# A change to a kernel

A Trainium2 kernel in raw Bass. Each change is traced through the code before it is run; then its result is given, and at the end why.

## The inputs

From the reference program:

~~~python
kernel_name = 'mk_macaron_d1_jaxref_r8_6294f9'
~~~

The reference program's inputs, by name, type and shape:

~~~text
L0_attn_u: float32 [2, 1024, 512]
L0_attn_Lambda_ri: float32 [64, 2]
L0_attn_p_ri: float32 [64, 2]
L0_attn_q_ri: float32 [64, 2]
L0_attn_Vc_ri: float32 [64, 64, 2]
L0_attn_Ct_ri: float32 [1, 64, 2]
L0_attn_Bp: float32 [64, 1]
L0_attn_D: float32 [1]
L0_attn_log_step: float32 [1]
L0_ffn_gate_q: int32 [1376, 512]
L0_ffn_gate_scale: float32 [1376]
L0_ffn_gate_A: float32 [512, 32]
L0_ffn_gate_B: float32 [32, 1376]
L0_ffn_up_q: int32 [1376, 512]
L0_ffn_up_scale: float32 [1376]
L0_ffn_up_A: float32 [512, 32]
L0_ffn_up_B: float32 [32, 1376]
L0_ffn_down_q: int32 [512, 1376]
L0_ffn_down_scale: float32 [512]
L0_ffn_down_A: float32 [1376, 32]
L0_ffn_down_B: float32 [32, 512]
~~~

## The kernel

This version passes the check below. Parts that the changes do not touch are left out, as marked.

~~~python
from contextlib import ExitStack
import concourse.bass as bass
from concourse import mybir
ALU = mybir.AluOpType
ACT = mybir.ActivationFunctionType
F32, F16, I32 = mybir.dt.float32, mybir.dt.float16, mybir.dt.int32
P = 128
Q_ZERO, Q_STEP, LR_SCALE, EPS = 7.5, 0.005, 0.02, 1e-5
Z_SCALE = 2.0 ** 11
A_SCALE = B_SCALE = 2.0 ** 8
P_SCALE = 2.0 ** 4
H_SCALE = 2.0 ** 2
CHUNKS = [(0, 2), (2, 5), (5, 8), (8, 11)]
def s4_macaron(nc, x_d, state_d, step_d, gq_d, uq_d, dq_d, scales_d, ds_d, a_d, b_d, da_d, db_d,
               omega_d, opk_d, tab_d, out_d):
    T, H = x_d.shape
    I = gq_d.shape[1]
    R = b_d.shape[0] // 4
    NS = state_d.shape[0]
    KH = H // P
    M = -(-I // P)
    LAST = I - (M - 1) * P
    SUBS = T // P
    TILES = T // 512
    TS = 4
    L = H
    rows = [P] * (M - 1) + [LAST]
    EVEN, ODD = (M + 1) // 2, M // 2
    x_v = x_d.rearrange("(s p) h -> p s h", p=P)
    out_v = out_d.rearrange("(s p) h -> p s h", p=P)
    def uses(n, m):
        return n * (EVEN if m % 2 == 0 else ODD) + m // 2
    with ExitStack() as ctx:
        def sb(name, shape, dt=F32):
            return ctx.enter_context(nc.sbuf_tensor(name, shape, dt))
        def sem(name):
            return ctx.enter_context(nc.semaphore(name))
        bank = [ctx.enter_context(nc.psum_tensor(f"bank{i}", [P, 512], F32)) for i in range(8)]
        X = sb("X", [P, SUBS, H])
        gq_raw = sb("gq_raw", [P, KH, I], I32)
        uq_raw = sb("uq_raw", [P, KH, I], I32)
        DQ = (M + 1) // 2
# ... lines 43 to 54 left out
        PT = sb("PT", [P, 2, 512], F16)
# ... lines 56 to 60 left out
        rstd = sb("rstd", [P, TS, 1])
        minus_half = sb("minus_half", [P, SUBS])
        c_stats = sb("c_stats", [P, 6])
        c_meanvar = sb("c_meanvar", [P, 2])
        c_nmean = sb("c_nmean", [P, SUBS])
        c_bias = sb("c_bias", [P, SUBS])
        c_veps = sb("c_veps", [P, SUBS])
        c_rstd = sb("c_rstd", [P, SUBS])
        zs = sb("zs", [P, 2, H])
        z16 = sb("z16", [P, TS, 2, H], F16)
# ... lines 71 to 94 left out
        def parts(tensor, shapes, start=0):
            names = "pabc"[:len(tensor.shape)]
            flat = tensor[tuple(slice(start if i == 1 else 0, d) for i, d in enumerate(tensor.shape))]
            if len(tensor.shape) > 2:
                flat = flat.rearrange(f"{' '.join(names)} -> p ({' '.join(names[1:])})")
# ... lines 100 to 152 left out
        s_inverse = sem("s4_inverses_ready")
        s_bmm = sem("s4_b_mm")
        s_exp = sem("s4_step_exp")
        s_res = sem("s4_resolvents_ready")
        s_cauchy = sem("s4_cauchy_mm")
        s_phase = sem("s4_phase_ready")
        s_toep = sem("s4_toeplitz_mm")
        s_tcopy = sem("s4_toeplitz_copied")
        s_masked = sem("s4_toeplitz_masked")
        s_max = sem("s4_toeplitz_max")
        s_maxmm = sem("s4_max_everywhere")
        s_split = sem("s4_toeplitz_split")
        class Ffn:
            def __init__(self):
                def s(what):
                    return sem(f"ffn_{what}")
                def two(what):
                    return [s(f"{what}_{b}") for b in range(2)]
                self.agg, self.var, self.rstd = s("ln_aggregated"), s("ln_var"), s("ln_rstd")
                self.zs, self.zhi, self.z16 = s("zs"), s("z_hi"), s("z16")
                self.tp0, self.xT0 = s("first_x_transposed"), s("first_xT_ready")
                self.xT = [s(f"xT_sub{j}_ready") for j in range(4)]
                self.p_mm, self.p_hi, self.p_stack = s("p_mm"), s("p_hi"), s("p_stack")
                self.p_t0, self.PT0 = s("first_p_transposed"), s("first_PT_ready")
                self.PT = two("PT_ready")
                self.pd_mm, self.pd_hi, self.pd_out = s("pd_mm"), s("pd_hi"), s("pd_ready")
                self.g_mm, self.gl_mm, self.u_mm, self.ul_mm = s("g_mm"), s("gl_mm"), s("u_mm"), s("ul_mm")
                self.tg, self.tu, self.g, self.u = two("tg"), two("tu"), two("g"), two("u")
                self.silu, self.h, self.hhi, self.hlo = two("silu"), two("h"), two("hhi"), two("hlo")
                self.d_mm, self.d_read = two("d_mm"), two("d_read")
                self.dl_mm, self.dsum, self.x_out = s("dl_mm"), s("dsum"), s("x_updated")
        f = Ffn()
        c_agg, c_var, c_rs, c_nb = (sem("conv_aggregated"), sem("conv_var"), sem("conv_rstd"),
                                    sem("conv_bias"))
        c_zs, c_zhi, c_z16 = sem("conv_zs"), sem("conv_z_hi"), sem("conv_z16")
        c_zT = [sem(f"conv_zT_{j}_ready") for j in range(TS)]
        c_mm = [sem(f"conv_mm_{b}") for b in range(2)]
        c_out = [sem(f"conv_out_{b}") for b in range(2)]
        LN_STEP = {TS + 2 * q: q for q in range(TS)}
        P_STEP = {2 * TS + 2 * q: q for q in range(TS)}
        def after(eng, semaphore, count):
            if not isinstance(count, int) or count > 0:
                eng.wait_ge(semaphore, count)
        block = ctx.enter_context(nc.Block())
        def at(s):
            return X[:, bass.ds(s, 1), :].rearrange("p a h -> p (a h)")
        @block.sync
        def _(sp):
            for j in range(TS):
                sp.dma_start(X[:, j, :], x_v[:, j, :]).then_inc(s_x[j], 16)
            gq_v = gq_d.rearrange("(k p) i -> p k i", p=P)
            uq_v = uq_d.rearrange("(k p) i -> p k i", p=P)
            for c, (m0, m1) in enumerate(CHUNKS):
                cols = slice(m0 * P, min(m1 * P, I))
                sp.dma_start(gq_raw[:, :, cols], gq_v[:, :, cols]).then_inc(s_q[c], 16)
                sp.dma_start(uq_raw[:, :, cols], uq_v[:, :, cols]).then_inc(s_q[c], 16)
                if c == 0:
                    for g in range(2):
                        sp.dma_start(b_raw[:, g, :], b_d[:, g, :]).then_inc(s_lrb[g], 16)
            sp.dma_start(X[:, TS:2 * TS, :], x_v[:, TS:2 * TS, :]).then_inc(s_xrest[0], 16)
            sp.dma_start(dq_raw[:, :, :],
                         dq_d[0:DQ * P, :].rearrange("(m p) h -> p m h", p=P)).then_inc(s_dq[0], 16)
            sp.dma_start(da_raw, da_d).then_inc(s_lrd, 16)
            sp.dma_start(db_raw, db_d).then_inc(s_lrd, 16)
            sp.dma_start(d_scale[:, :], ds_d.partition_broadcast(P)).then_inc(s_lrd, 16)
            sp.dma_start(state[:, :], state_d).then_inc(s_kin, 16)
            sp.dma_start(omega_im[:, :], omega_d[2, :].partition_broadcast(NS)).then_inc(s_kin, 16)
            sp.dma_start(opk[:, :, :], opk_d).then_inc(s_kin, 16)
            sp.dma_start(X[:, 2 * TS:SUBS, :], x_v[:, 2 * TS:SUBS, :]).then_inc(s_xrest[1], 16)
            sp.wait_ge(s_dcast, DQ)
            sp.dma_start(dq_raw[:, 0:M - 1 - DQ, :],
                         dq_d[DQ * P:(M - 1) * P, :].rearrange("(m p) h -> p m h", p=P)).then_inc(s_dq[1], 16)
            sp.dma_start(dq_raw[0:LAST, M - 1 - DQ, :], dq_d[(M - 1) * P:I, :]).then_inc(s_dq[1], 16)
            sp.wait_ge(s_gcast, len(CHUNKS))
            sp.dma_start(tab, tab_d.rearrange("c (k p) m -> p c k m", p=P)).then_inc(s_tab, 16)
            sp.dma_start(omega_re, omega_d[0:2, :].partition_broadcast(NS)).then_inc(s_tab, 16)
            def transpose(n, what, j):
                cols = slice(j * P, (j + 1) * P)
                if what == "x":
                    sp.wait_ge(f.z16, n * TS + j + 1)
                    sp.sem_inc(s_released, 1)
                    sp.dma_start(xT[:, :, :, cols].rearrange("p a k t -> p (a k) t"),
                                 z16[:, j, :, :].rearrange("p a h -> p (a h)"), transpose=True)\
                        .then_inc(f.xT[j], 16)
                else:
                    sp.wait_ge(f.p_stack, n * TS + j + 1)
                    sp.sem_inc(s_released, 1)
                    sp.dma_start(PT[:, :, cols], p_stack[:, j % 2, :, :, :].rearrange("p g a r -> p (g a r)"),
                                 transpose=True).then_inc(f.PT[j % 2], 16)
            def transposes(n):
                sp.wait_ge(f.ul_mm, n * M)
                for what, j in ("x", 0), ("x", 1), ("x", 2), ("p", 0), ("x", 3), ("p", 1), ("p", 2), ("p", 3):
                    transpose(n, what, j)
            def conv_transposes(i):
                sp.wait_ge(c_z16, i + 1)
                if i >= TS:
                    sp.wait_ge(c_mm[i % 2], (i - TS) // 2 + 1)
                sp.dma_start(czT[:, i % TS, :, :, :].rearrange("p a k t -> p (a k) t"),
                             cz16[:, i % TS, :, :].rearrange("p a h -> p (a h)"), transpose=True)\
                    .then_inc(c_zT[i % TS], 16)
            with sp.Fori(1, TILES) as n:
                transposes(n)
            for i in range(TS):
                conv_transposes(i)
            for i in range(SUBS):
                if i + TS < SUBS:
                    conv_transposes(i + TS)
                if i - 1 in LN_STEP:
                    transpose(TILES, "x", LN_STEP[i - 1])
                if i in P_STEP:
                    transpose(TILES, "p", P_STEP[i])
            with sp.Fori(TILES + 1, 2 * TILES) as n:
                transposes(n)
            with sp.Fori(0, SUBS) as s:
                sp.wait_ge(f.x_out, s + (SUBS + 1))
                sp.dma_start(out_v[:, bass.ds(s, 1), :], X[:, bass.ds(s, 1), :]).then_inc(s_out, 16)
            sp.wait_ge(s_out, 16 * SUBS)
        @block.gpsimd
        def _(pool):
            pool.memset(minus_half[:, :], -0.5).then_inc(s_const, 1)
            pool.memset(ones[:, :], 1.0).then_inc(s_const, 1)
            pool.memset(ident[:, :], 0.0).then_inc(s_const, 1)
            pool.memset(ident16[:, :], 0.0).then_inc(s_const, 1)
            pool.wait_ge(s_const, 4)
            for m in (ident, ident16):
                pool.affine_select(out=m[:, :], in_=m[:, :], compare_op=ALU.not_equal, fill=1.0, base=0,
                                   pattern=[[-1, P]], channel_multiplier=1).then_inc(s_ident, 1)
            def ln_rstd(k, b):
                after(pool, f.zs, k - TS + 1)
                pool.wait_ge(f.var, k + 1)
                pool.tensor_tensor(rstd[:, b, :], veps[:, b, :], minus_half[:, 0:1], ALU.pow)\
                    .then_inc(f.rstd, 1)
            def cast_gate(c):
                cols = slice(CHUNKS[c][0] * P, min(CHUNKS[c][1] * P, I))
                pool.wait_ge(s_q[c], 32)
                pool.tensor_scalar(gw[:, :, cols], gq_raw[:, :, cols], -Q_ZERO, 1.0, ALU.add, ALU.mult)\
                    .then_inc(s_gcast, 1)
            def tile_rstds(n, subs=range(TS)):
                for j in subs:
                    ln_rstd(n * TS + j, j)
            steps = [0]
            def link(ins):
                steps[0] += 1
                ins.then_inc(s_kp, 1)
                pool.wait_ge(s_kp, steps[0])
            def s4_norms_real():
                pool.wait_ge(s_kin, 48)
                pool.wait_ge(s_exp, 1)
                pool.wait_ge(s_tab, 32)
                pool.tensor_scalar(nlam[:, :], lam, -1.0, None, ALU.mult)
                link(pool.tensor_scalar(a_step[:, 1:2], a_step[:, 0:1], 2.0, None, ALU.mult))
                link(pool.tensor_tensor(a_step[:, 2:3], nlam[:, 0:1], a_step[:, 1:2], ALU.subtract))
                pool.tensor_scalar(den[:, 0, :], omega_re[:, 0, :], a_step[:, 1:2], None, ALU.mult)
                pool.tensor_scalar(dsq[:, 0, :], omega_re[:, 1, :], nlam[:, 0:1], None, ALU.mult)
                link(pool.tensor_scalar(dsq[:, 1, :], omega_im[:, :], lam[:, 1:2], None, ALU.mult))
                link(pool.tensor_tensor(den[:, 0, :], den[:, 0, :], dsq[:, 0, :], ALU.add))
                link(pool.tensor_tensor(den[:, 0, :], den[:, 0, :], dsq[:, 1, :], ALU.add))
            def s4_norms_imag():
                pool.tensor_scalar(den[:, 1, :], omega_im[:, :], a_step[:, 2:3], None, ALU.mult)
                link(pool.tensor_scalar(dsq[:, 1, :], omega_re[:, 1, :], nlam[:, 1:2], None, ALU.mult))
                link(pool.tensor_tensor(den[:, 1, :], den[:, 1, :], dsq[:, 1, :], ALU.add))
                pool.tensor_tensor(dsq[:, 0, :], den[:, 0, :], den[:, 0, :], ALU.mult)
                link(pool.tensor_tensor(dsq[:, 1, :], den[:, 1, :], den[:, 1, :], ALU.mult))
                pool.tensor_tensor(dsq[:, 0, :], dsq[:, 0, :], dsq[:, 1, :], ALU.add).then_inc(s_den, 1)
            tile_rstds(0)
            for c in range(len(CHUNKS)):
                cast_gate(c)
            for m in range(M):
                if m in (0, DQ):
                    pool.wait_ge(s_dq[m // DQ], 16 if m == 0 else 32)
                pool.tensor_scalar(dw[0:rows[m], m, :], dq_raw[0:rows[m], m % DQ, :], -Q_ZERO, 1.0,
                                   ALU.add, ALU.mult).then_inc(s_dcast, 1)
            tile_rstds(1, range(0, 3))
            s4_norms_real()
            tile_rstds(1, range(3, TS))
            s4_norms_imag()
            with pool.Fori(2, TILES) as n:
                tile_rstds(n)
            def conv_rstds(c, subs):
                pool.wait_ge(c_var, subs.stop)
                pool.tensor_tensor(c_rstd[:, subs], c_veps[:, subs], minus_half[:, subs], ALU.pow)\
                    .then_inc(c_rs, 1)
                pool.wait_ge(c_rs, c + 1)
                pool.tensor_tensor(c_bias[:, subs], c_nmean[:, subs], c_rstd[:, subs], ALU.mult)\
                    .then_inc(c_nb, 1)
            def conv_low(i):
                b, j = i % 2, i % TS
                pool.wait_ge(c_zhi, i + 1)
                pool.tensor_tensor(cz16[:, j, 1, :], czs[:, b, :], cz16[:, j, 0, :], ALU.subtract)\
                    .then_inc(c_z16, 1)
            conv_rstds(0, slice(0, SUBS - TS))
            pool.wait_ge(s_tcopy, 1)
            pool.affine_select(out=toep[:, 0:P], in_=toep[:, 0:P], compare_op=ALU.is_ge, fill=0.0, base=0,
                               pattern=[[1, P]], channel_multiplier=-1).then_inc(s_masked, 1)
            conv_rstds(1, slice(SUBS - TS, SUBS))
            for i in range(TS, SUBS):
                conv_low(i)
                if i - TS in LN_STEP:
                    q = LN_STEP[i - TS]
                    ln_rstd(SUBS + q, q)
            with pool.Fori(TILES + 1, 2 * TILES) as n:
                tile_rstds(n)
        @block.scalar
        def _(act):
            act.dma_start(step_in[:, :], step_d.partition_broadcast(P)).then_inc(s_step_in, 16)
            act.dma_start(a_raw, a_d.rearrange("(k p) r -> p k r", p=P)).then_inc(s_lr, 16)
            act.dma_start(scales[:, :, :], scales_d).then_inc(s_scale_in, 16)
            act.wait_ge(s_step_in, 16)
            nc.scalar.activation(a_step[:, 0:1], step_in[0:NS, 0:1], ACT.Exp, scale=-1.0).then_inc(s_exp, 1)
            def p_high(n, j):
                act.wait_ge(f.p_mm, n * TS + j + 1)
                if isinstance(n, int) and n * TS + j < TS + 2:
                    after(act, f.p_t0, n * TS + j - 1)
                else:
                    act.wait_ge(f.PT[j % 2], (n - 1) * 32 + j // 2 * 16)
                for slot, part in ((0, 0), (3, 0), (2, 1)):
                    last = nc.scalar.activation(
                        p_stack[:, j % 2, :, slot, :],
                        bank[1][:, part * 2 * R:(part + 1) * 2 * R].rearrange("p (g r) -> p g r", g=2),
                        ACT.Copy, scale=P_SCALE / (Z_SCALE * A_SCALE))
                last.then_inc(f.p_hi, 1)
            def p_out(j):
                act.wait_ge(f.p_t0, j + 1)
                nc.scalar.activation(PT[:, :, j * P:(j + 1) * P],
                                     bank[7][:, 0:P].bitcast(F16).rearrange("p (a t) -> p a t", a=2),
                                     ACT.Copy).then_inc(f.PT0, 1)
            def pd_high(n):
                act.wait_ge(f.pd_mm, n + 1)
                after(act, f.dl_mm, n * TS)
                nc.scalar.activation(PdT[:, :], bank[0][:, :], ACT.Copy,
                                     scale=1.0 / (H_SCALE * A_SCALE)).then_inc(f.pd_hi, 1)
            def x_out(j, k, bank_t):
                act.wait_ge(f.tp0, k + 1)
                nc.scalar.activation(xT[:, :, :, j * P:(j + 1) * P],
                                     bank[bank_t][:, :].bitcast(F16).rearrange("p (a k t) -> p a k t", a=2, k=KH),
                                     ACT.Copy).then_inc(f.xT0, 1)
            def scaled(out, in_, g, m):
                return nc.scalar.activation(out, in_, ACT.Copy, scale=scales[0:rows[m], g, m:m + 1])
            def h_high(n, m):
                b, r = m % 2, rows[m]
                act.wait_ge(f.h[b], uses(n, m) + 1)
                nc.scalar.activation(hT[0:r, m, 0, :], h32[0:r, b, :], ACT.Copy, scale=H_SCALE)\
                    .then_inc(f.hhi[b], 1)
            def tile(n, more, s4=False):
                for m in range(M):
                    b, r, k = m % 2, rows[m], uses(n, m)
                    if isinstance(n, int) and n == 0 and m in (1, 3):
                        cast_up(2 + m // 2)
                    act.wait_ge(f.g_mm, n * M + m + 1)
                    after(act, f.g[b], k)
                    scaled(tg[0:r, b, :], bank[0][0:r, :], 0, m).then_inc(f.tg[b], 1)
                    if m:
                        h_high(n, m - 1)
                    act.wait_ge(f.u_mm, n * M + m + 1)
                    after(act, f.u[b], k)
                    scaled(tu[0:r, b, :], bank[1][0:r, :], 1, m).then_inc(f.tu[b], 1)
                    act.wait_ge(f.g[b], k + 1)
                    after(act, f.h[b], k)
                    nc.scalar.activation(silu[0:r, b, :], g32[0:r, b, :], ACT.Silu).then_inc(f.silu[b], 1)
                h_high(n, M - 1)
                pd_high(n)
                if more:
                    for j in range(TS):
                        p_high(n + 1, j)
                if s4:
                    act.wait_ge(s_toep, 1)
                    nc.scalar.activation(toep[:, :], bank[2][:, :], ACT.Copy).then_inc(s_tcopy, 1)
                    for i in range(TS):
                        conv_norm(i)
            def conv_norm(i):
                b, j = i % 2, i % TS
                act.wait_ge(c_nb, 1 + i // (SUBS - TS))
                after(act, c_z16, i - 1)
                nc.scalar.activation(czs[:, b, :], X[:, i, :], ACT.Identity, bias=c_bias[:, i:i + 1],
                                     scale=c_rstd[:, i:i + 1]).then_inc(c_zs, 1)
                act.wait_ge(c_zs, i + 1)
                after(act, c_zT[j], i // TS * 16)
                nc.scalar.activation(cz16[:, j, 0, :], czs[:, b, :], ACT.Copy).then_inc(c_zhi, 1)
            def cast_up(c):
                act.wait_ge(s_q[c], 32)
                cols = slice(CHUNKS[c][0] * P, min(CHUNKS[c][1] * P, I))
                nc.scalar.activation(uw[:, :, cols], uq_raw[:, :, cols], ACT.Copy, bias=-Q_ZERO)\
                    .then_inc(s_ucast, 1)
            def b_high(g):
                act.wait_ge(s_lrb[g], 16)
                nc.scalar.activation((gb_w, ub_w)[g][:, :], b_raw[:, g, :], ACT.Copy, scale=B_SCALE)\
                    .then_inc(s_bhi, 1)
            for j in range(TS + 1):
                if j < TS:
                    x_out(j, j, 2 + j % 2)
                if j >= 1:
                    p_high(0, j - 1)
                if j in (2, 3):
                    b_high(j - 2)
                if j >= 2:
                    p_out(j - 2)
                if j == 1:
                    cast_up(0)
            p_out(TS - 1)
            cast_up(1)
            act.wait_ge(s_scales, 1)
            act.wait_ge(s_bw, 2)
            tile(0, True)
            with act.Fori(1, TILES - 1) as n:
                tile(n, True)
            tile(TILES - 1, False, s4=True)
            for i in range(SUBS):
                if i + TS < SUBS:
                    conv_norm(i + TS)
                if i in P_STEP:
                    p_high(TILES, P_STEP[i])
            tile(TILES, True)
            with act.Fori(TILES + 1, 2 * TILES - 1) as n:
                tile(n, True)
            tile(2 * TILES - 1, False)
        @block.vector
        def _(dve):
            V = nc.vector
            def ln_stats(k, b, s):
                V.bn_stats(stats[:, :], at(s))
                dve.drain()
                V.bn_aggr(meanvar[:, b, :], stats[:, :]).then_inc(f.agg, 1)
                dve.wait_ge(f.agg, k + 1)
                V.tensor_scalar(veps[:, b, :], meanvar[:, b, 1:2], EPS, 1.0 / Z_SCALE ** 2,
                                ALU.add, ALU.mult).then_inc(f.var, 1)
            def ln_apply(n, j, s):
                b, k = j % 2, n * TS + j
                after(dve, f.z16, k - 1)
                dve.wait_ge(f.rstd, k + 1)
                V.tensor_scalar(zs[:, b, :], at(s), meanvar[:, j, 0:1], rstd[:, j, :],
                                ALU.subtract, ALU.mult).then_inc(f.zs, 1)
                dve.wait_ge(f.zs, k + 1)
                if isinstance(n, int) and n == 1:
                    dve.wait_ge(f.tp0, j + 1)
                else:
                    after(dve, f.xT[j], (n - 1) * 16)
                V.tensor_copy(z16[:, j, 0, :], zs[:, b, :]).then_inc(f.zhi, 1)
                dve.wait_ge(f.zhi, k + 1)
                V.tensor_tensor(z16[:, j, 1, :], zs[:, b, :], z16[:, j, 0, :], ALU.subtract)\
                    .then_inc(f.z16, 1)
            def p_split(n, j):
                dve.wait_ge(f.p_hi, n * TS + j + 1)
                V.scalar_tensor_tensor(p_stack[:, j % 2, :, 1, :],
                                       bank[1][:, 0:2 * R].rearrange("p (g r) -> p g r", g=2),
                                       P_SCALE / (Z_SCALE * A_SCALE), p_stack[:, j % 2, :, 0, :],
                                       ALU.mult, ALU.subtract).then_inc(f.p_stack, 1)
            def pd_split(n):
                dve.wait_ge(f.pd_hi, n + 1)
                V.scalar_tensor_tensor(PdT[R:2 * R, :], bank[0][R:2 * R, :], 1.0 / (H_SCALE * A_SCALE),
                                       PdT[R:2 * R, :], ALU.mult, ALU.subtract).then_inc(f.pd_out, 1)
            def h_low(n, m):
                b, r = m % 2, rows[m]
                dve.wait_ge(f.hhi[b], uses(n, m) + 1)
                V.scalar_tensor_tensor(hT[0:r, m, 1, :], h32[0:r, b, :], H_SCALE, hT[0:r, m, 0, :],
                                       ALU.mult, ALU.subtract).then_inc(f.hlo[b], 1)
            def down_read(n, j):
                b, k = j % 2, n * TS + j
                dve.wait_ge(f.d_mm[b], n * 2 + j // 2 + 1)
                after(dve, f.dsum, k - 1)
                V.tensor_tensor(dtmp[:, b, :], bank[4 + b][:, :], d_scale[:, :], ALU.mult)\
                    .then_inc(f.d_read[b], 1)
            def down_add(n, j, base):
                b, k = j % 2, n * TS + j
                s = k - base * TS
                dve.wait_ge(f.dl_mm, k + 1)
                after(dve, f.x_out, k)
                dve.wait_ge(f.d_read[b], n * 2 + j // 2 + 1)
                V.scalar_tensor_tensor(dsum[:, :], bank[6][:, :], 0.5 * LR_SCALE / B_SCALE,
                                       dtmp[:, b, :], ALU.mult, ALU.add).then_inc(f.dsum, 1)
                dve.wait_ge(f.dsum, k + 1)
                V.tensor_tensor(at(s), at(s), dsum[:, :], ALU.add).then_inc(f.x_out, 1)
                if base == 0:
                    dve.drain()
                    V.bn_stats(c_stats[:, :], at(s))
                    dve.drain()
                    V.bn_aggr(c_meanvar[:, :], c_stats[:, :]).then_inc(c_agg, 1)
                    dve.wait_ge(c_agg, s + 1)
                    V.tensor_scalar(c_nmean[:, bass.ds(s, 1)], c_meanvar[:, 0:1], -1.0, None, ALU.mult)
                    V.tensor_scalar(c_veps[:, bass.ds(s, 1)], c_meanvar[:, 1:2], EPS, 1.0 / Z_SCALE ** 2,
                                    ALU.add, ALU.mult).then_inc(c_var, 1)
            def tile(n, base, more, s4=False):
                c = LR_SCALE / (P_SCALE * B_SCALE)
                k0 = (n + 1) * TS
                x0 = k0 - base * TS
                for m in range(M):
                    b, r, k = m % 2, rows[m], uses(n, m)
                    dve.wait_ge(f.tg[b], k + 1)
                    dve.wait_ge(f.gl_mm, n * M + m + 1)
                    after(dve, f.silu[b], k)
                    V.scalar_tensor_tensor(g32[0:r, b, :], bank[2][0:r, :], c, tg[0:r, b, :],
                                           ALU.mult, ALU.add).then_inc(f.g[b], 1)
                    if m:
                        h_low(n, m - 1)
                    if isinstance(n, int) and n == 0 and m == 1:
                        dve.wait_ge(s_xrest[0], 16)
                    if isinstance(n, int) and n == 0 and m == 4:
                        low_rank_down()
                    dve.wait_ge(f.tu[b], k + 1)
                    dve.wait_ge(f.ul_mm, n * M + m + 1)
                    after(dve, f.h[b], k)
                    V.scalar_tensor_tensor(u32[0:r, b, :], bank[3][0:r, :], c, tu[0:r, b, :],
                                           ALU.mult, ALU.add).then_inc(f.u[b], 1)
                    dve.wait_ge(f.u[b], k + 1)
                    dve.wait_ge(f.silu[b], k + 1)
                    after(dve, f.hlo[b], k)
                    V.tensor_tensor(h32[0:r, b, :], silu[0:r, b, :], u32[0:r, b, :], ALU.mult)\
                        .then_inc(f.h[b], 1)
                    if more and m in (1, 3, 6, 8):
                        j = (1, 3, 6, 8).index(m)
                        ln_stats(k0 + j, j, x0 + j)
                    if more and m in (5, 7):
                        j = (5, 7).index(m)
                        ln_apply(n + 1, j, x0 + j)
                    if s4:
                        if m == 0:
                            s4_resolvents()
                        if m == 2:
                            s4_sums()
                        if m == 3:
                            s4_roots()
                        if m in (5, 7):
                            s4_phase(m - 5, m - 3)
                h_low(n, M - 1)
                if more:
                    for j in (2, 3):
                        ln_apply(n + 1, j, x0 + j)
                pd_split(n)
                if more:
                    p_split(n + 1, 0)
                    p_split(n + 1, 1)
                down_read(n, 0)
                if more:
                    p_split(n + 1, 2)
                down_add(n, 0, base)
                if more:
                    p_split(n + 1, 3)
                down_read(n, 1)
                down_add(n, 1, base)
                if s4:
                    s4_diagonal()
                    s4_maximum()
                    for i in range(TS):
                        conv_low(i)
                if isinstance(n, int) and n == 0:
                    s4_vectors()
                    s4_inverse(0)
                for j in (2, 3):
                    down_read(n, j)
                    down_add(n, j, base)
                    if s4 and j == 2:
                        s4_split()
                    if isinstance(n, int) and n == 0 and j == 2:
                        s4_inverse(1)
            def low_rank_a():
                dve.wait_ge(s_lr, 16)
                V.tensor_scalar(a_w[:, :, 0:2 * R], a_raw, A_SCALE, None, ALU.mult).then_inc(s_ahi, 1)
                dve.wait_ge(s_ahi, 1)
                V.scalar_tensor_tensor(a_w[:, :, 2 * R:4 * R], a_raw, A_SCALE, a_w[:, :, 0:2 * R],
                                       ALU.mult, ALU.subtract).then_inc(s_aw, 1)
            def low_rank_b():
                dve.wait_ge(s_scale_in, 16)
                V.tensor_scalar(scales[:, :, :], scales[:, :, :], Q_STEP / Z_SCALE, None, ALU.mult)\
                    .then_inc(s_scales, 1)
                last = slice(3 * R, 4 * R)
                for g, w in enumerate((gb_w, ub_w)):
                    dve.wait_ge(s_bhi, g + 1)
                    V.scalar_tensor_tensor(w[last, :], b_raw[last, g, :], B_SCALE, w[last, :],
                                           ALU.mult, ALU.subtract).then_inc(s_bw, 1)
            def low_rank_down():
                dve.wait_ge(s_lrd, 48)
                last = slice(3 * R, 4 * R)
                V.tensor_scalar(d_scale[:, :], d_scale[:, :], 0.5 * Q_STEP / H_SCALE, None, ALU.mult)
                V.tensor_scalar(db_w[:, :], db_raw, B_SCALE, None, ALU.mult)
                for slot in (0, 1, 3):
                    hi = V.tensor_scalar(da_w[:, :, slot, :], da_raw, A_SCALE, None, ALU.mult)
                hi.then_inc(s_dhi, 1)
                dve.wait_ge(s_dhi, 1)
                V.scalar_tensor_tensor(db_w[last, :], db_raw[last, :], B_SCALE, db_w[last, :],
                                       ALU.mult, ALU.subtract)
                V.scalar_tensor_tensor(da_w[:, :, 2, :], da_raw, A_SCALE, da_w[:, :, 0, :],
                                       ALU.mult, ALU.subtract).then_inc(s_dw, 1)
            steps = [0]
            def link(ins):
                steps[0] += 1
                ins.then_inc(s_k, 1)
                dve.wait_ge(s_k, steps[0])
            def s4_vectors():
                dve.wait_ge(s_kin, 48)
                dve.wait_ge(s_bmm, 1)
                V.tensor_copy(rr[:, :, 0], bank[7][0:NS, 0:2])
                link(V.tensor_copy(rr[:, :, 1], pv))
                for i in range(2):
                    lr, li = lv[:, i, 0:1], lv[:, i, 1:2]
                    V.tensor_scalar(vt[:, 0, :], rr[:, 1, :], li, None, ALU.mult)
                    link(V.tensor_scalar(vt[:, 1, :], rr[:, 0, :], li, None, ALU.mult))
                    V.scalar_tensor_tensor(w1[:, 2 * i:2 * i + 2], rr[:, 0, :], lr, vt[:, 0, :],
                                           ALU.mult, ALU.add)
                    link(V.scalar_tensor_tensor(w1[:, 4 + 2 * i:6 + 2 * i], rr[:, 1, :], lr, vt[:, 1, :],
                                                ALU.mult, ALU.subtract))
                V.tensor_scalar(w2[:, 0:4], w1[:, 4:8], -1.0, None, ALU.mult)
                V.tensor_copy(w2[:, 4:8], w1[:, 0:4])
            def s4_inverse(half):
                dve.wait_ge(s_den, 1)
                cols = slice(half * L // 2, (half + 1) * L // 2)
                V.reciprocal(dsq[:, 1, cols], dsq[:, 0, cols]).then_inc(s_inverse, 1)
            def s4_resolvents():
                dve.wait_ge(s_inverse, 2)
                V.tensor_tensor(res[:, 0, :], den[:, 0, :], dsq[:, 1, :], ALU.mult)
                V.scalar_tensor_tensor(res[:, 1, :], den[:, 1, :], -1.0, dsq[:, 1, :],
                                       ALU.mult, ALU.mult).then_inc(s_res, 1)
            def product(o, ar, ai, br, bi):
                V.tensor_tensor(cw[:, 12, :], ar, br, ALU.mult)
                V.tensor_tensor(cw[:, 13, :], ai, bi, ALU.mult)
                V.tensor_tensor(cw[:, 14, :], ar, bi, ALU.mult)
                link(V.tensor_tensor(cw[:, 15, :], ai, br, ALU.mult))
                V.tensor_tensor(cw[:, o, :], cw[:, 12, :], cw[:, 13, :], ALU.subtract)
                link(V.tensor_tensor(cw[:, o + 1, :], cw[:, 14, :], cw[:, 15, :], ALU.add))
            def s4_sums():
                dve.wait_ge(s_cauchy, 1)
                link(V.tensor_copy(cs[:, :, :], bank[5][:, 0:8 * KH].rearrange("p (k c) -> p k c", c=8)))
                product(0, cs[:, :, 1], cs[:, :, 5], cs[:, :, 2], cs[:, :, 6])
                product(2, opk[:, 0, :], opk[:, 1, :], cw[:, 0, :], cw[:, 1, :])
                product(4, opk[:, 0, :], opk[:, 1, :], cs[:, :, 3], cs[:, :, 7])
                link(V.tensor_scalar(cw[:, 4, :], cw[:, 4, :], 1.0, None, ALU.add))
            def s4_roots():
                V.tensor_tensor(cw[:, 6, :], cw[:, 4, :], cw[:, 4, :], ALU.mult)
                link(V.tensor_tensor(cw[:, 7, :], cw[:, 5, :], cw[:, 5, :], ALU.mult))
                link(V.tensor_tensor(cw[:, 6, :], cw[:, 6, :], cw[:, 7, :], ALU.add))
                link(V.reciprocal(cw[:, 7, :], cw[:, 6, :]))
                V.tensor_tensor(cw[:, 8, :], cw[:, 4, :], cw[:, 7, :], ALU.mult)
                link(V.scalar_tensor_tensor(cw[:, 9, :], cw[:, 5, :], -1.0, cw[:, 7, :],
                                            ALU.mult, ALU.mult))
                product(10, cw[:, 2, :], cw[:, 3, :], cw[:, 8, :], cw[:, 9, :])
                V.tensor_tensor(cw[:, 0, :], cs[:, :, 0], cw[:, 10, :], ALU.subtract)
                link(V.tensor_tensor(cw[:, 1, :], cs[:, :, 4], cw[:, 11, :], ALU.subtract))
                link(V.tensor_scalar(cw[:, 2:4, :], cw[:, 0:2, :], 2.0 / (L * Z_SCALE), None, ALU.mult))
            def s4_phase(k0, k1):
                dve.wait_ge(s_tab, 32)
                for k in range(k0, k1):
                    at_r, at_i = cw[:, 2, k:k + 1], cw[:, 3, k:k + 1]
                    cos, sin = tab[:, 0, k, 0:P], tab[:, 1, k, 0:P]
                    V.tensor_scalar(ptmp[:, 0, :], sin, at_i, None, ALU.mult)
                    link(V.tensor_scalar(ptmp[:, 1, :], cos, at_i, None, ALU.mult))
                    V.scalar_tensor_tensor(phase[:, 0, k, :], cos, at_r, ptmp[:, 0, :], ALU.mult, ALU.add)
                    link(V.scalar_tensor_tensor(phase[:, 1, k, :], sin, at_r, ptmp[:, 1, :],
                                                ALU.mult, ALU.subtract))
                if k1 == KH:
                    V.tensor_scalar(d_col[:, :], step_in[:, 1:2], 1.0 / Z_SCALE, None, ALU.mult)\
                        .then_inc(s_phase, 1)
            def s4_diagonal():
                dve.wait_ge(s_phase, 1)
                dve.wait_ge(s_masked, 1)
                dve.wait_ge(s_ident, 2)
                V.scalar_tensor_tensor(toep[:, 0:P], ident[:, :], d_col[:, :], toep[:, 0:P],
                                       ALU.mult, ALU.add).then_inc(s_masked, 1)
            def s4_maximum():
                dve.wait_ge(s_masked, 2)
                V.tensor_reduce(k_max[:, :], toep[0:1, :], mybir.AxisListType.X, ALU.max,
                                apply_absolute_value=True).then_inc(s_max, 1)
            def s4_split():
                dve.wait_ge(s_maxmm, 1)
                link(V.tensor_scalar(k_scale[:, 0:1], bank[3][:, 0:1], 1e-30, 2.0 ** -13, ALU.max, ALU.mult))
                link(V.reciprocal(k_scale[:, 1:2], k_scale[:, 0:1]))
                link(V.tensor_scalar(toep[:, :], toep[:, :], k_scale[:, 1:2], None, ALU.mult))
                link(V.tensor_copy(toep16[:, 0, :], toep[:, :]))
                V.tensor_tensor(toep16[:, 1, :], toep[:, :], toep16[:, 0, :], ALU.subtract).then_inc(s_split, 1)
            def conv_low(i):
                b, j = i % 2, i % TS
                dve.wait_ge(c_zhi, i + 1)
                V.tensor_tensor(cz16[:, j, 1, :], czs[:, b, :], cz16[:, j, 0, :], ALU.subtract)\
                    .then_inc(c_z16, 1)
            def conv_add(i):
                b = i % 2
                dve.wait_ge(c_mm[b], i // 2 + 1)
                V.scalar_tensor_tensor(X[:, i, :], bank[4 + b][:, :], k_scale[:, 0:1], X[:, i, :],
                                       ALU.mult, ALU.add).then_inc(c_out[b], 1)
# ... lines 729 to 741 left out
            with dve.Fori(1, TILES - 1) as n:
                tile(n, 0, True)
            tile(TILES - 1, 0, False, s4=True)
            for i in range(SUBS):
                if i in LN_STEP:
                    q = LN_STEP[i]
                    dve.wait_ge(c_out[q % 2], q // 2 + 1)
                    ln_stats(SUBS + q, q, q)
                conv_add(i)
                if i - 1 in LN_STEP:
                    ln_apply(TILES, LN_STEP[i - 1], LN_STEP[i - 1])
                if i in P_STEP:
                    p_split(TILES, P_STEP[i])
            for b in range(2):
                dve.wait_ge(c_out[b], SUBS // 2)
            tile(TILES, TILES, True)
            with dve.Fori(TILES + 1, 2 * TILES - 1) as n:
# ... lines 759 to 761 left out
        def _(pe):
            mm = nc.tensor.matmul
            def x_transpose(j, k, bank_t):
                pe.wait_ge(f.z16, k + 1)
                after(pe, f.xT0, k - 1)
                dst = bank[bank_t][:, :].bitcast(F16).rearrange("p (a k t) -> p a k t", a=2, k=KH)
                for a in range(2):
                    for c in range(KH):
                        last = nc.tensor.transpose(dst[:, a, c, :], z16[:, j, a, c * P:(c + 1) * P],
                                                   ident16[:, :])
                last.then_inc(f.tp0, 1)
            def p_product(n, j):
                if isinstance(n, int) and n == 0:
                    pe.wait_ge(f.xT0, j + 1)
                else:
                    pe.wait_ge(f.xT[j], n * 16)
                after(pe, f.p_stack, n * TS + j)
                for c in range(KH):
                    for a in range(2):
                        last = mm(bank[1][:, 0:4 * R], xT[:, a, c, j * P:(j + 1) * P], a_w[:, c, :],
                                  start=(c == 0 and a == 0), stop=(c == KH - 1 and a == 1))
                last.then_inc(f.p_mm, 1)
            def p_transpose(j):
                pe.wait_ge(f.p_stack, j + 1)
                after(pe, f.PT0, j)
                for g in range(2):
                    last = nc.tensor.transpose(bank[7][:, g * P // 2:(g + 1) * P // 2].bitcast(F16),
                                               p_stack[:, j % 2, g, :, :].rearrange("p a r -> p (a r)"), ident16[:, :])
                last.then_inc(f.p_t0, 1)
            def pd_product(n, half):
# ... lines 792 to 795 left out
                for m in (range(0, DQ), range(DQ, M))[half]:
                    if m >= M - 2:
                        pe.wait_ge(f.hlo[m % 2], uses(n, m) + 1)
                    for a in range(2):
                        last = mm(bank[0][:, :], da_w[0:rows[m], m, :, :].rearrange("p a r -> p (a r)"),
                                  hT[0:rows[m], m, a, :], start=(m == 0 and a == 0),
                                  stop=(m == M - 1 and a == 1))
                if half:
                    last.then_inc(f.pd_mm, 1)
            def down_low(n, j):
                pe.wait_ge(f.pd_out, n + 1)
                after(pe, f.dsum, n * TS + j)
                mm(bank[6][:, :], PdT[:, j * P:(j + 1) * P], db_w[:, :], start=True, stop=True)\
                    .then_inc(f.dl_mm, 1)
            def down_half(n, j, half):
                b = j % 2
                if half == 0:
                    after(pe, f.d_read[b], n * 2 + j // 2)
                for m in (range(0, DQ), range(DQ, M))[half]:
                    if j == 0 and isinstance(n, int) and n == 0:
                        pe.wait_ge(s_dcast, m + 1)
                    for a in range(2):
                        last = mm(bank[4 + b][:, :], hT[0:rows[m], m, a, j * P:(j + 1) * P],
                                  dw[0:rows[m], m, :], start=(m == 0 and a == 0),
                                  stop=(m == M - 1 and a == 1))
                if half:
                    last.then_inc(f.d_mm[b], 1)
            def tile(n, more, s4=False, first=False):
                for m in range(M):
                    r, pb = rows[m], (m - 1) % 2 if m else (M - 1) % 2
                    before = uses(n, m - 1) + 1 if m else n * EVEN
                    cols = slice(m * P, m * P + r)
                    def product(g):
                        w, dst, done = ((gw, bank[0], f.g_mm), (uw, bank[1], f.u_mm))[g]
                        after(pe, (f.tg, f.tu)[g][pb], before)
                        if m == 0 and g == 1:
                            pe.wait_ge(f.p_stack, n * TS + TS)
                        if isinstance(n, int) and n == 0:
                            pe.wait_ge((s_gcast, s_ucast)[g], 1 + sum(m >= m1 for _, m1 in CHUNKS))
                        for c in range(KH):
                            for a in range(2):
                                last = mm(dst[0:r, :], w[:, c, cols], xT[:, a, c, :],
                                          start=(c == 0 and a == 0), stop=(c == KH - 1 and a == 1))
                        last.then_inc(done, 1)
                    def low_rank(g):
                        w, dst, done = ((gb_w, bank[2], f.gl_mm), (ub_w, bank[3], f.ul_mm))[g]
                        after(pe, (f.g, f.u)[g][pb], before)
                        if m == 0 and g == 0:
                            if isinstance(n, int) and n == 0:
                                pe.wait_ge(f.PT0, TS)
                            else:
                                for b in range(2):
                                    pe.wait_ge(f.PT[b], n * 32)
                        if isinstance(n, int) and n == 0 and m == 0:
                            pe.wait_ge(s_bw, g + 1)
                        mm(dst[0:r, :], w[:, cols], PT[:, g, :], start=True, stop=True).then_inc(done, 1)
                    product(0)
                    late = first and m == 0
                    if not late:
                        low_rank(0)
                    elif n == 0:
                        p_transpose(TS - 1)
                    product(1)
                    if late:
                        low_rank(0)
                    low_rank(1)
                    if s4 and m == 1:
                        cauchy(n)
                if isinstance(n, int) and n == 0:
                    pe.wait_ge(s_dw, 1)
                    pe.wait_ge(s_kin, 48)
                    for c in range(2):
                        last = mm(bank[7][0:NS, c:c + 1], vct[:, c, :], bp, start=True, stop=True)
                    last.then_inc(s_bmm, 1)
                pd_product(n, 0)
                pd_product(n, 1)
                if more:
                    p_product(n + 1, 0)
                down_half(n, 0, 0)
                if more:
                    p_product(n + 1, 1)
                down_half(n, 0, 1)
                down_low(n, 0)
                down_half(n, 1, 0)
                if more:
                    p_product(n + 1, 2)
                if s4:
                    toeplitz(n)
                down_half(n, 1, 1)
                down_low(n, 1)
                if more:
                    p_product(n + 1, 3)
                for j in (2, 3):
                    down_half(n, j, 0)
                    down_half(n, j, 1)
                    down_low(n, j)
                    if s4 and j == 2:
                        toeplitz_max()
            def cauchy(n):
                pe.wait_ge(s_res, 1)
                pe.wait_ge(f.d_read[1], n * 2)
                for k in range(KH):
                    cols = slice(8 * k, 8 * k + 8)
                    mm(bank[5][:, cols], res[:, 0, k * P:(k + 1) * P], w1[:, :], start=True, stop=False)
                    last = mm(bank[5][:, cols], res[:, 1, k * P:(k + 1) * P], w2[:, :], start=False, stop=True)
                last.then_inc(s_cauchy, 1)
            def toeplitz(n):
                pe.wait_ge(s_phase, 1)
                for k in range(KH):
                    for c in range(2):
                        last = mm(bank[2][:, :], phase[:, c, k, :], tab[:, c, k, :],
                                  start=(k == 0 and c == 0), stop=(k == KH - 1 and c == 1))
                last.then_inc(s_toep, 1)
            def toeplitz_max():
                pe.wait_ge(s_const, 4)
                pe.wait_ge(s_max, 1)
                mm(bank[3][:, 0:1], ones[:, :], k_max[:, :], start=True, stop=True).then_inc(s_maxmm, 1)
            def conv_product(i):
                b, j = i % 2, i % TS
                pe.wait_ge(c_zT[j], (i // TS + 1) * 16)
                if i < 2:
                    pe.wait_ge(f.d_read[b], 2 * TILES)
                after(pe, c_out[b], i // 2)
                for c in range(KH):
                    for a, t in (0, 0), (1, 0), (0, 1):
                        last = mm(bank[4 + b][:, c * P:L], czT[:, j, a, c, :], toep16[:, t, 0:L - c * P],
                                  start=(c == 0 and a == 0 and t == 0), stop=(c == KH - 1 and t == 1))
                last.then_inc(c_mm[b], 1)
            pe.wait_ge(s_ident, 2)
# ... lines 925 to 934 left out
            with pe.Fori(1, TILES - 1) as n:
                tile(n, True)
            tile(TILES - 1, False, s4=True)
            pe.wait_ge(s_split, 1)
            for i in range(SUBS):
                conv_product(i)
                if i in P_STEP:
                    p_product(TILES, P_STEP[i])
            tile(TILES, True, first=True)
            with pe.Fori(TILES + 1, 2 * TILES - 1) as n:
                tile(n, True)
            tile(2 * TILES - 1, False)
_OUT = ((2, 1024, 512), "float32")
def kernel(**inputs):
# ... lines 949 to 953 left out
    H = a["L0_attn_u"].shape[-1]
    I = a["L0_ffn_gate_q"].shape[0]
    M = -(-I // P)
    def columns(v):
        padded = _np.zeros(M * P, v.dtype)
        padded[:I] = v
        return padded.reshape(M, P).T
# ... lines 961 to 972 left out
    data = [
# ... lines 974 to 980 left out
        ("b", _np.tile(_np.stack([a["L0_ffn_gate_B"], a["L0_ffn_up_B"]], axis=1), (4, 1, 1))),
        ("down_a", down_a), ("down_b", _np.tile(a["L0_ffn_down_B"], (4, 1))),
# ... lines 983 to 986 left out
    for name, v in data:
        v = _np.ascontiguousarray(v)
        arrays[f"in_{name}"] = v
        args.append(nc.dram_tensor(f"in_{name}", v.shape, _mybir.dt.from_np(v.dtype), kind="ExternalInput").ap())
    shape, dtype = _OUT
    out = nc.dram_tensor("out_x", (shape[0] * shape[1], shape[2]), _mybir.dt.from_np(_np.dtype(dtype)),
# ... lines 993 to 997 left out
~~~

## The check

Each version is built for the chip and then run in the instruction-level simulator with its race detector on. The run must end, and the outputs must be finite and agree with the reference within bounds. A version can fail by a data race, a semaphore race, a deadlock, NaN or inf, wrong values, a read of memory that it has not written, or a refusal by the build. The simulator fills memory that was never written with NaN and refuses most reads of bytes that still belong to an earlier tile. The race detector takes semaphore waits and drains, with what follows from them, as order. Queue order serves between TensorE's matmuls and transposes, except in the row-tile case below; on another engine it does not order a compute instruction's write after an earlier compute instruction's read, whatever the distance. It also counts as data races, when nothing orders them, two engines on one PSUM bank and 32-partition quadrant, reads included; two matmuls from different row tiles of one tiling mode into one bank and quadrant; and two Pool instructions in which different Q7 cores both read or both write the same 16 partitions, the cores being counted from each operand's start partition. A wait on an engine's compute instruction covers its earlier compute instructions. Most reads of SBUF or PSUM bytes last written under another tensor's name are refused, padding included.

## Change 1, to the kernel above

~~~diff
--- before.py
+++ after.py
@@ -188,8 +188,8 @@
         c_zT = [sem(f"conv_zT_{j}_ready") for j in range(TS)]
         c_mm = [sem(f"conv_mm_{b}") for b in range(2)]
         c_out = [sem(f"conv_out_{b}") for b in range(2)]
-        LN_STEP = {TS + 2 * q: q for q in range(TS)}
-        P_STEP = {2 * TS + 2 * q: q for q in range(TS)}
+        LN_STEP = {TS - 1 + 2 * q: q for q in range(TS)}
+        P_STEP = {2 * TS - 1 + 2 * q: q for q in range(TS)}
         def after(eng, semaphore, count):
             if not isinstance(count, int) or count > 0:
                 eng.wait_ge(semaphore, count)
@@ -344,9 +344,10 @@
             pool.wait_ge(s_tcopy, 1)
             pool.affine_select(out=toep[:, 0:P], in_=toep[:, 0:P], compare_op=ALU.is_ge, fill=0.0, base=0,
                                pattern=[[1, P]], channel_multiplier=-1).then_inc(s_masked, 1)
-            conv_rstds(1, slice(SUBS - TS, SUBS))
             for i in range(TS, SUBS):
                 conv_low(i)
+                if i == 2 * TS - 1:
+                    conv_rstds(1, slice(SUBS - TS, SUBS))
                 if i - TS in LN_STEP:
                     q = LN_STEP[i - TS]
                     ln_rstd(SUBS + q, q)
@@ -565,13 +566,15 @@
                         ln_apply(n + 1, j, x0 + j)
                     if s4:
                         if m == 0:
+                            s4_inverse(1)
+                        if m == 1:
                             s4_resolvents()
-                        if m == 2:
+                        if m == 3:
                             s4_sums()
-                        if m == 3:
+                        if m == 4:
                             s4_roots()
-                        if m in (5, 7):
-                            s4_phase(m - 5, m - 3)
+                        if m in (6, 8):
+                            s4_phase(m - 6, m - 4)
                 h_low(n, M - 1)
                 if more:
                     for j in (2, 3):
@@ -593,16 +596,14 @@
                     s4_maximum()
                     for i in range(TS):
                         conv_low(i)
+                        if i == 1:
+                            s4_split()
                 if isinstance(n, int) and n == 0:
                     s4_vectors()
                     s4_inverse(0)
                 for j in (2, 3):
                     down_read(n, j)
                     down_add(n, j, base)
-                    if s4 and j == 2:
-                        s4_split()
-                    if isinstance(n, int) and n == 0 and j == 2:
-                        s4_inverse(1)
             def low_rank_a():
                 dve.wait_ge(s_lr, 16)
                 V.tensor_scalar(a_w[:, :, 0:2 * R], a_raw, A_SCALE, None, ALU.mult).then_inc(s_ahi, 1)
@@ -859,7 +860,7 @@
                     if late:
                         low_rank(0)
                     low_rank(1)
-                    if s4 and m == 1:
+                    if s4 and m == 2:
                         cauchy(n)
                 if isinstance(n, int) and n == 0:
                     pe.wait_ge(s_dw, 1)
~~~

### Trace

1. Hunks in order.
- `LN_STEP` becomes {3,5,7,9}, `P_STEP` {7,9,11,13} (SUBS=16, TS=4, TILES=4 from 2x1024 rows). Touched: steps on all five queues; `f.*` semaphores, X, z16, p_stack.
- Pool: `conv_rstds(1, slice(12, 16))` moves from before the `conv_low` loop to after `conv_low(7)`. Touched: `c_var`, `c_rs`, `c_nb`, `c_z16`.
- Vector tile, s4: `s4_inverse(1)` at m=0, resolvents m=1, sums m=3, roots m=4, phase m=6 and 8. Touched: dsq, res, cw, phase; `s_inverse`, `s_res`, `s_phase`; bank 5.
- Vector tail: `s4_split` moves to after `conv_low(1)`; the old calls of split and inverse are removed. Touched: bank 3, toep, toep16.
- TensorE: `cauchy` at m=2 instead of m=1, bank 5.
Left out are, among others, parts of kernel, parts and pd_product, including the buffer carving.

2. Step tables: does any queue wait on itself round a loop? Vector step 3 waits `c_out[0]` >= 1, given by `conv_add(0)`, then does `ln_stats(16, 0, 0)`. Pool reaches `ln_rstd(16, 0)` at i=7, after `conv_low(7)`. That needs `c_zhi` >= 8, from ScalarE `conv_norm(7)` at its step 3. Vector `ln_apply` runs at step 4, and SP's x transpose at step 4. TensorE `p_product(4, 0)` at step 7 waits `f.xT[0]` >= 64: tiles 1 to 3 give 48 and this transpose 16. ScalarE `p_high` and Vector `p_split` at step 7 follow.
Middle trip, q=1: Pool i=9 needs `conv_norm(9)` at ScalarE step 5, which waits `c_zT[1]` >= 32, from `conv_transposes(5)`, which waits `c_mm[1]` >= 1. Last, q=3: Pool i=13 needs `conv_norm(13)` at ScalarE step 9, after `p_high` of step 7, whose chain began at Vector step 3. Vector waits for it only at step 10, and p for q=3 is at step 13. No cycle.

3. Moved inverse. The old place was tile 0; the new one is tile 3, m=0. `s4_resolvents` has `dve.wait_ge(s_inverse, 2)`; the counts are 1 from tile 0 and 1 from m=0, so m=1 passes. Its own `dve.wait_ge(s_den, 1)` covers Pool's uses of dsq. `link` counts follow build order, and neither function links. This hunk closes at the `s_inverse` wait.

4. `cauchy` after m=2's products waits `s_res` >= 1, which Vector gives at the end of m=1, needing only TensorE's m=1 products. `s4_sums` at m=3 waits `s_cauchy`, issued before TensorE's m=3. No deadlock. Bank 5 is read by Vector at m=3. The next TensorE write there, `down_half(n, 1, 0)`, follows the printed `pe.wait_ge(f.hlo[m % 2], uses(n, m) + 1)` for m=10 (CHUNKS ends at 11, so M=11), and that Vector instruction is after m=3. Phase ends at m=8, where k1=4=KH, so `s_phase` is raised before `toeplitz`. The same hlo wait for m=10 covers the last Vector read of bank 2.

5. Does the earlier `s4_split` hang on `s_maxmm`? `toeplitz_max` follows `down_half(n, 2, ...)` and `down_low(n, 2)`. These want `f.d_read[0]` >= 2n+1, from `down_read(n, 0)`, and `f.dsum` >= 4n+2, from `down_add(n, 1)`. Both come before `s4_diagonal` on Vector. Then `s_max`, from `s4_maximum`, also precedes the split. `conv_low(1)` needs `c_zhi` >= 2, and ScalarE's `conv_norm(0)` and `conv_norm(1)` need no `c_z16`. So the wait is met. The toep rewrite follows the reduction's read through `s_max` and `s_maxmm`.

6. The moved `conv_rstds(1, ...)` carries `pool.wait_ge(c_var, 16)`. What did that wait order besides its own operands? The 16th `c_var` comes from Vector's `down_add(3, 3)`, which stands after Vector's `conv_low(0..3)` in tile 3. So Pool's `conv_low(4)` used to start only after Vector's `conv_low(3)`. Both functions end in `.then_inc(c_z16, 1)`, on one semaphore from two engines.

7. What now precedes Pool's `conv_low(4)`? `conv_rstds(0)` waits `c_var` >= 12; then `s_tcopy` >= 1; then `pool.wait_ge(c_zhi, 5)`. The fifth `c_zhi` is ScalarE's `conv_norm(4)`, with `c_nb` >= 1, `after(act, c_z16, 3)`, `c_zs` >= 5 and `c_zT[0]` >= 16. `c_z16` >= 3 means Vector's `conv_low(0..2)`. `c_zT[0]` >= 16 comes from `conv_transposes(0)`, which waits `c_z16` >= 1 only. None of these contains Vector's `conv_low(3)`, which waits only `c_zhi` >= 4.

8. Could an indirect path supply it? ScalarE's first `p_high` in this stretch is at step 7, and SP's transposes 1 to 3 are not awaited by `conv_norm(4)`. Pool's i=4 has no `ln_rstd`, as 0 is not in LN_STEP. `c_mm`, `s_split` and `f.x_out` are not on the path either. So the fourth increment of `c_z16` can be Vector's `conv_low(3)` or Pool's `conv_low(4)`.

9. Who reads that count? SP's `conv_transposes(3)` has `sp.wait_ge(c_z16, 4)` before its DMA reads `cz16[:, 3, :, :]`. If Pool's increment arrives first, the low half in slot 3 is not yet written. ScalarE's `conv_norm(5)` likewise waits for 4 before rewriting `czs[:, 1, :]`, which Vector's `conv_low(3)` reads. Two unordered increments can meet either wait. In usual timing Vector's conv_low(3) likely lands first, since `conv_norm(4)` takes two activations after the count of 3, so values may well come out right; the order is still not established.

10. Other effects of that hunk: `c_nb` >= 2 is first wanted by `conv_norm(12)` at ScalarE step 8; Pool gives it at i=7, needing `conv_norm(7)` of step 3. `c_rs` >= 2 still follows its own increment. No hang.

11. Weighing: the inverse, cauchy, split and step tables close on printed waits. The one fault is the lost order between Vector's `conv_low(3)` and Pool's `conv_low(4)` on `c_z16`. It is a structural property of the waits, independent of timing, so the race detector is expected to report a semaphore race; the possible data race on cz16 is its consequence.

Verdict before the run: it fails with a semaphore race (chance of passing: 6 in 100).

### Result

The version failed with a semaphore race.

~~~text
SemaphoreRace: Pool (I-380) increments semaphore 204:conv_z16 from 4 to 5 and is not ordered after Activation (I-1017)'s wait for it >= 4, which can be met by DVE (I-2699) (incremented it to 4) and also by this update: on hardware the wait may pass after either.
~~~

## Trying a fix

Steps 6 to 9 found this: Pool I-380 is `conv_low(4)`, raising `c_z16` from 4 to 5; DVE I-2699 is Vector's `conv_low(3)`; Activation I-1017 is the wait for 4 in `conv_norm(5)`. Pool's loop must start only after Vector's fourth increment.

~~~diff
--- before.py
+++ after.py
@@ -345,4 +345,5 @@
             pool.affine_select(out=toep[:, 0:P], in_=toep[:, 0:P], compare_op=ALU.is_ge, fill=0.0, base=0,
                                pattern=[[1, P]], channel_multiplier=-1).then_inc(s_masked, 1)
+            pool.wait_ge(c_z16, TS)
             for i in range(TS, SUBS):
                 conv_low(i)
~~~

Pool's increments 5 to 16 now follow Vector's four, so every wait for at most 4 counts Vector's alone. The new risk is a deadlock: Vector's `conv_low(3)` needs `conv_norm(3)`, hence `c_nb` >= 1, and the split's `s_maxmm`, hence Pool's `s_masked`; Pool gives both before the new wait. No count changes. A second fault behind the first, perhaps in the left-out buffer carving, remains possible but unlikely. Chance of passing: 88 in 100.

The patched version passed the check.

The pass confirms that with `pool.wait_ge(c_z16, TS)` neither the reported race nor a deadlock remains; the patched version was not run on a chip. It cures the fault and gives up the overlap of Pool's `conv_low(4)` with Vector's `conv_low(3)`. "Pool's loop must start only after Vector's fourth increment" holds for one shared semaphore whose waits keep their counts; a second semaphore for Pool, with both consumers routed, would also serve. No hunk was tested alone.

## Why change 1 failed

The deciding rule is the detector's: an increment that a wait did not count is safe when it is ordered after that wait, or after the increments that the wait counted; it races only when it is ordered after neither. In change 1 Pool's `conv_low(4)` was ordered after neither. The new line supplies the second.

Before the change, the wait for 16 in the second `conv_rstds` call, `pool.wait_ge(c_var, subs.stop)`, supplied it by standing ahead of Pool's first `conv_low`.

A run on a chip could go wrong: the Trainium skill's architecture page says engines run independently and order only through semaphores. If Pool came first, ScalarE could overwrite `czs[:, 1, :]` and SP could transpose an unfinished `cz16[:, 3, :, :]`. The failing run did not show that order: in its message DVE raised the count to 4 and Pool then raised it from 4 to 5.

The trace in hindsight. Steps 6 to 9 decided it and hold: the count of 16 in the moved wait, the missing path from Vector's `conv_low(3)` to Pool's `conv_low(4)`, and the readers of count 4. The message names the Activation reader that step 9 gave; the SP reader is not named.

Step 4 took M=11 from `CHUNKS` and used the printed part of pd_product, whose opening is left out. The failing run does not settle the hang questions of steps 2 to 5 and 10; the patched version keeps those moves and ended, in the simulator only.

To carry over. When a block with a wait is moved behind increments on a semaphore that two engines raise, check whether that wait was what put one engine's increments before the other's, and test each consumer's count against both producers.
